# A change to a kernel

A Trainium2 kernel in raw Bass. Each change is traced through the code before it is run; then its result is given, and at the end why.

## The inputs

From the reference program:

~~~python
kernel_name = 'mk_decoder_preln_d2_seqx_r4_66af73'
~~~

The reference program's inputs, by name, type and shape:

~~~text
x: float32 [4, 512, 256]
ctx_1024: float32 [4, 512, 256]
L0_attn_W_attn: float32 [768, 256]
L0_attn_b_attn: float32 [768]
L0_attn_W_proj: float32 [256, 256]
L0_attn_b_proj: float32 [256]
L0_ffn_router_w: float32 [8, 256]
L0_ffn_experts_bias: float32 [8]
L0_ffn_w1: float32 [8, 256, 512]
L0_ffn_w3: float32 [8, 256, 512]
L0_ffn_w2: float32 [8, 512, 256]
L0_ffn_sw1: float32 [1, 256, 512]
L0_ffn_sw3: float32 [1, 256, 512]
L0_ffn_sw2: float32 [1, 512, 256]
L1_attn_W_qkv: float32 [768, 256]
L1_attn_b_qkv: float32 [768]
L1_attn_W_out: float32 [256, 256]
L1_attn_b_out: float32 [256]
L1_xattn_Wq: float32 [256, 256]
L1_xattn_bq: float32 [256]
L1_xattn_Wkv: float32 [256, 512]
L1_xattn_bkv: float32 [512]
L1_xattn_Wo: float32 [256, 256]
L1_xattn_bo: float32 [256]
L1_ffn_gate_w: float32 [8, 256]
L1_ffn_w1: float32 [8, 1024, 256]
L1_ffn_w2: float32 [8, 256, 1024]
L1_ffn_w3: float32 [8, 1024, 256]
~~~

## The kernel

This version passes the check below. Parts that the changes do not touch are left out, as marked.

~~~python
from contextlib import ExitStack
import numpy as np
import concourse.bass as bass
from concourse import mybir
F32 = mybir.dt.float32
F32R = mybir.dt.float32r
BF16 = mybir.dt.bfloat16
I32 = mybir.dt.int32
U32 = mybir.dt.uint32
ALU = mybir.AluOpType
ACT = mybir.ActivationFunctionType
AX = mybir.AxisListType
P = 128
B, T, D = 4, 512, 256
NT = T // P
CC = D // P
H, HD = 16, 16
GH = 4
NG = H // GH
# ... lines 20 to 23 left out
class Steps:
    def __init__(self, sem, per):
        self.sem, self.per = sem, per
    def begin(self, eng):
        eng.sem_inc(self.sem, self.per)
    def count(self, b, step):
        return (b + 1) * self.per + step + 1
    def wait(self, eng, b, step):
        eng.wait_ge(self.sem, self.count(b, step))
def wait_all(eng, *waits):
    values = [s.count(b, step) for s, b, step in waits]
    for v in values:
        eng.compute_val(v)
    for (s, _, _), v in zip(waits, values):
        eng.wait_ge(s.sem, v)
def batch_body(eng, nb, body):
    with eng.Fori(0, nb - 1) as b:
        body(b, b + 1)
    body(nb - 1, None)
def attention_slot(b, g, nxt, prev, kind):
# ... lines 44 to 46 left out
    rows = (b, g + 1) if g < 3 else (nxt, 0)
# ... lines 48 to 55 left out
        if nxt is not None and j in rests:
# ... lines 57 to 87 left out
        if nxt is not None and j in preps:
# ... lines 89 to 125 left out
def run_attention(eng, kind, do, at_turn=None):
    def steps(schedule):
        for kind, b, g, j in schedule:
            if kind in do:
                do[kind](b, g, j)
    def slots(b, nxt, after):
        for g in range(1, NG):
            steps(attention_slot(b, g, nxt, b, kind))
        if nxt is not None:
            steps(attention_slot(nxt, 0, after, b, kind))
    steps(attention_prologue(kind))
    steps(attention_slot(0, 0, 1, None, kind))
    with eng.Fori(0, B - 2) as b:
# ... lines 139 to 141 left out
    if at_turn:
        at_turn(B - 2)
    slots(B - 2, B - 1, None)
    slots(B - 1, None, None)
    steps(attention_tail(B - 1, kind))
def attention(nc, tag, x, const, w, kind):
    cross, causal = kind == "cross", kind == "causal"
    with ExitStack() as ctx:
        def sb(name, shape, dt=F32):
            return ctx.enter_context(nc.sbuf_tensor(f"{tag}_sb_{name}", shape, dt))
        def ps(name, shape, dt=F32):
            return ctx.enter_context(nc.psum_tensor(f"{tag}_{name}", shape, dt))
# ... lines 154 to 156 left out
        def steps(name, per):
            return Steps(sem(name), per)
        sems = []
        ctx.callback(nc.all_engine_barrier)
        ctx.callback(nc.clear_and_free_semaphores, sems)
        wqkv = sb("wqkv", [P, CC, 3 * D])
        wout = sb("wout", [P, NG, D])
        bqk = sb("bqk", [P, 2 * CC])
        bv = sb("bv", [1 if cross else P, D])
        bo = sb("bo", [1, D]) if cross else None
        stats = sb("stats", [P, NT, 6])
        mv = sb("mv", [P, NT, 2])
        rstd = sb("rstd", [P, 2, NT])
        xn = sb("xn", [P, NT, D])
        xnT = sb("xnT", [P, CC, T])
        ctxT = sb("ctxT", [P, CC, T]) if cross else None
# ... lines 173 to 177 left out
        v = sb("v", [P, B, NT, D])
# ... lines 179 to 203 left out
        ln_stats = steps("ln_stats", 2 * NT)
        ln_rstd = steps("ln_rstd", 2)
        xn_done = steps("xn_done", NT)
# ... lines 207 to 226 left out
        x_added = steps("x_added", 2 * NG)
# ... lines 228 to 238 left out
        def stacks_wait(eng, b, i):
            if isinstance(b, int) and b == 0:
                return
            for g in (2 * (i % 2), 2 * (i % 2) + 1):
                eng.wait_ge(*((stacked[g], b * 12 * 16) if i < 2 else (kstacked[g], b * 6 * 16)))
# ... lines 244 to 247 left out
        block = ctx.enter_context(nc.Block())
        @block.sync
        def _(sp):
# ... lines 251 to 253 left out
            sp.dma_start(bv[:, :], w["bv"] if cross else w["bv"].to_broadcast([P, D])).then_inc(w_in, 16)
            if cross:
                sp.dma_start(bo[:, :], w["bo"]).then_inc(w_in, 16)
            def context_in(b, *_):
                m_ready.wait(sp, b - 1, 7)
                sp.dma_start(ctxT[:, :, :], w["ctxT"][bass.ds(b, 1)].rearrange("o (c p) t -> p (o c) t", p=P)
                             ).then_inc(ctx_in, 16)
            def stack(b, g, _):
                hg = g // 2
                wait_all(sp, (hi_done, b, hg), (lo_done, b, hg), (s_ready, b - 1, 8 * g + 7))
                for p in (2 * g, 2 * g + 1):
                    r = 32 * (p % 4)
                    for e in range(2):
                        for blk, part in enumerate((hi, lo, hi)):
                            at = 32 * blk + 16 * e
                            sp.dma_start(qst[e][at:at + 16, p, :].bitcast(F32),
                                         part[r + 16 * e:r + 16 * e + 16, hg, :].bitcast(F32)
                                         ).then_inc(stacked[g], 16)
            def rows(b, g, _):
# ... lines 273 to 278 left out
            run_attention(sp, kind, {"STACK": stack} | ({"LN1": context_in} if cross else {"M": rows}))
        @block.gpsimd
        def _(pool):
            ln_rstd.begin(pool)
            k_free.begin(pool)
            if not cross:
                vaug_done.begin(pool)
            def ln(b, *_):
                ln_stats.wait(pool, b, 2 * NT - 1)
                xn_done.wait(pool, b - 1, NT - 1)
                pool.tensor_tensor(rstd[:, 0, :], mv[:, :, 1], const["eps"][:, :], ALU.add).then_inc(ln_rstd.sem, 1)
                ln_rstd.wait(pool, b, 0)
                pool.tensor_tensor(rstd[:, 1, :], rstd[:, 0, :], const["minus_half"][:, :], ALU.pow
                                   ).then_inc(ln_rstd.sem, 1)
# ... lines 293 to 301 left out
            def stack(b, g, _):
# ... lines 303 to 307 left out
                for p in (2 * g, 2 * g + 1):
                    r = 32 * (p % 4)
                    for blk, part in enumerate((hi, hi, lo)):
                        pool.dma_start(kst[32 * blk:32 * blk + 32, p, :].bitcast(F32),
                                       part[r:r + 32, 2 + hg, :].bitcast(F32)).then_inc(kstacked[g], 16)
            def v_group(b, g, _):
# ... lines 314 to 317 left out
                src = v[:, bass.ds(b, 1), :, :]
# ... lines 319 to 326 left out
        def _(dve):
            for s in (ln_stats, xn_done, m_dve, lo_done, a_max, z_read, rz_wide, o_normed, x_added,
                      ) + ((kmax_done, rz_done, vaug_done) if cross else ()):
                s.begin(dve)
            def ln(b, *_):
                if causal and isinstance(b, int) and b == 1:
                    dve.wait_ge(const["x_in"], 16)
                ln_stats.wait(dve, b - 1, 2 * NT - 1)
                for t in range(NT):
                    dve.bn_stats(stats[:, t, :], x[:, bass.ds(b * NT + t, 1), :]).then_inc(ln_stats.sem, 1)
                ln_stats.wait(dve, b, NT - 1)
                ln_rstd.wait(dve, b - 1, 1)
                xn_done.wait(dve, b - 1, NT - 1)
                dve.memset(nothing[:, :], 0.0)
                for t in range(NT):
                    dve.bn_aggr(mv[:, t, :], stats[:, t, :]).then_inc(ln_stats.sem, 1)
            def normal(b, *_):
                ln_stats.wait(dve, b, 2 * NT - 1)
                ln_rstd.wait(dve, b, 1)
                m_ready.wait(dve, b - 1, 1)
                for t in range(NT):
                    dve.tensor_scalar(xn[:, t, :], x[:, bass.ds(b * NT + t, 1), :], mv[:, t, 0:1],
                                      rstd[:, 1, t:t + 1], ALU.subtract, ALU.mult).then_inc(xn_done.sem, 1)
# ... lines 350 to 368 left out
            def rest(b, use, _):
                i = use - 2
                hi_done.wait(dve, b, i)
                m_dve.wait(dve, b, i)
                stacks_wait(dve, b, i)
                dve.tensor_tensor(lo[:, i, :], qk[:, i, :], hi[:, i, :].bitcast(F32), ALU.subtract
                                  ).then_inc(lo_done.sem, 1)
# ... lines 376 to 393 left out
            def out(b, g, j):
                out_ready.wait(dve, b, 2 * g + j)
                if g:
                    x_added.wait(dve, b, 2 * g + j - 2)
                xs = x[:, bass.ds(b * NT + 2 * j, 2), :]
                dve.tensor_tensor(xs, m_ps[:, :].rearrange("p (t n) -> p t n", n=D), xs, ALU.add
                                  ).then_inc(x_added.sem, 1)
# ... lines 401 to 406 left out
            def scale_v(b, g, kt):
# ... lines 408 to 416 left out
                dve.tensor_tensor(vaug[:, kt, GH * g:GH * g + GH, 0:HD],
                                  v[:, bass.ds(b, 1), kt, GH * HD * g:GH * HD * (g + 1)].rearrange(
# ... lines 419 to 421 left out
            do = {"LN1": ln, "LN2": normal, "PREP": prep, "LO": rest, "OUT": out}
# ... lines 423 to 428 left out
        def _(act):
            for s in (m_act, row_read, hi_done, exp_done, o_copied):
                s.begin(act)
            def prep(b, use, _):
                m_ready.wait(act, b, use) if not 2 <= use < 6 else None
                if use < 2:
                    act.activation(xnT[:, use, :], m_ps[:, :], ACT.Copy).then_inc(m_act.sem, 1)
                elif use < 6:
# ... lines 437 to 440 left out
                    act.activation(hi[:, i, :], qk[:, i, :], ACT.Copy).then_inc(hi_done.sem, 1)
                else:
                    t = 2 * (use - 6)
                    act.activation(v[:, bass.ds(b, 1), t:t + 2, :].rearrange("p o t n -> p (o t) n"),
                                   m_ps[:, :].rearrange("p (t n) -> p t n", n=D), ACT.Copy
                                   ).then_inc(m_act.sem, 1)
            def negate_rows(b, g, _):
                row_ready.wait(act, b, g)
                act.activation(mT[:, g, :], m_ps[0:GH, :], ACT.Copy, scale=-1.0).then_inc(row_read.sem, 1)
# ... lines 450 to 464 left out
            def copy_o(b, g, _):
                pv_done.wait(act, b, NT * g + NT - 1)
                out_ready.wait(act, b, 2 * g - 1)
                act.activation(o[:, :], o_ps[:, :], ACT.Copy).then_inc(o_copied.sem, 1)
# ... lines 469 to 471 left out
        def _(pe):
            for s in (m_ready, row_ready, a_ready, s_ready, pv_done, z_ready, rz_ready, out_ready):
                s.begin(pe)
            m_reader = [None]
            def take_m(steps, b, step):
# ... lines 477 to 479 left out
                m_reader[0] = (steps, b, step)
            def at_turn(b):
                m_reader[0] = (m_dve, b + 1, 1)
            def prep(b, use, _):
                reader, step = reads_m(use)
                take_m(reader, b, step)
                if use < 2:
                    xn_done.wait(pe, b, NT - 1)
# ... lines 488 to 490 left out
                elif use < 6:
# ... lines 492 to 497 left out
                    src = ctxT if cross and i >= 2 else xnT
                    for c in range(CC):
                        ins = pe.matmul(m_ps[:, :], wqkv[:, c, i * P:(i + 1) * P], src[:, c, :],
                                        start=c == 0, stop=c == CC - 1)
                else:
                    src = ctxT if cross else xnT
                    for t in (2 * (use - 6), 2 * (use - 6) + 1):
                        at = m_ps[:, (t % 2) * D:(t % 2 + 1) * D]
                        if cross:
                            pe.matmul(at, const["ones"][0:1, 0:P], bv[:, :], start=True, stop=False)
                        for c in range(CC):
                            ins = pe.matmul(at, src[:, c, t * P:(t + 1) * P], wqkv[:, c, 2 * D:3 * D],
                                            start=not cross and c == 0, stop=c == CC - 1)
                ins.then_inc(m_ready.sem, 1)
            def scores_by_query(b, g, u):
# ... lines 513 to 518 left out
                at = a_ps[:, u % 2, 0:last]
                ins = pe.matmul(at, qst[h % 2][0:96, h // 2, qt * P:(qt + 1) * P], kst[0:96, h // 2, 0:last],
                                start=True, stop=not causal)
                if causal:
                    ins = pe.matmul(at[:, qt * P:last], const["ident_b"][:, :], const["mask_q"][:, :],
# ... lines 524 to 531 left out
            def scores_by_key(b, g, j):
# ... lines 533 to 539 left out
                c0, rows = first_col(kt), 96 if cross else 97
                for e in range(2):
                    at = scores[buffer_of(n)][:, e, c0:T]
                    ins = pe.matmul(at, kst[0:rows, p, kt * P:(kt + 1) * P], qst[e][0:rows, p, c0:T],
                                    start=True, stop=not causal)
                    if causal:
                        ins = pe.matmul(at[:, 0:P], const["ident_b"][:, :], const["mask_k"][:, :],
# ... lines 547 to 574 left out
                                    const["ident"][:, :],
                                    start=True, stop=True)
                ins.then_inc(rz_ready.sem, 1)
            def project(b, g, j):
                (o_copied if cross else o_normed).wait(pe, b, g)
                take_m(x_added, b, 2 * g + j)
                for t in (2 * j, 2 * j + 1):
                    at = m_ps[:, (t % 2) * D:(t % 2 + 1) * D]
                    biased = cross and g == 0
                    if biased:
                        pe.matmul(at, const["ones"][0:1, 0:P], bo[:, :], start=True, stop=False)
                    ins = pe.matmul(at, o[:, t * P:(t + 1) * P], wout[:, g, :], start=not biased, stop=True)
                ins.then_inc(out_ready.sem, 1)
            do = {"PREP": prep, "S": scores_by_key, "PV": probs_v, "OUT": project}
            if not cross:
                do |= {"A": scores_by_query, "M": max_rows, "Z": sums, "N": spread}
            run_attention(pe, kind, do, at_turn)
def load_constants(nc, ctx, x, inputs):
    const = {}
    def sb(name, shape, dt=F32):
        const[name] = ctx.enter_context(nc.sbuf_tensor(f"const_{name}", shape, dt))
        return const[name]
    ident, sums_of, rope, ones = sb("ident", [P, P]), sb("sums_of", [P, GH]), sb("rope", [P, T]), sb("ones", [P, P])
    minus_half, eps = sb("minus_half", [P, NT]), sb("eps", [P, NT])
    masks = sb("masks", [P, 2, P])
    iota = sb("iota", [P, 32])
    before = sb("before", [P, P])
    zeros = sb("zeros", [P, D])
    for name in ("rows", "outs"):
        const[name + "_dram"] = nc.dram_tensor(name + "_dram", (NBLK * BLK, D), F32, kind="Internal").ap()
    ident_b, mask_q, mask_k, before_b, ones_b = (sb(n, [P, P], BF16) for n in (
        "ident_b", "mask_q", "mask_k", "before_b", "ones_b"))
    const["x_in"] = ctx.enter_context(nc.semaphore("x_in"))
    const["rows_zeroed"] = ctx.enter_context(nc.semaphore("rows_zeroed"))
    loaded = ctx.enter_context(nc.semaphore("const_loaded"))
    made = ctx.enter_context(nc.semaphore("const_made"))
    with nc.Block() as block:
        @block.sync
        def _(sp):
            xs = inputs["x"].rearrange("b (t p) d -> p (b t) d", p=P)
            sp.dma_start(x[:, 0:NT, :], xs[:, 0:NT, :]).then_inc(loaded, 16)
            sp.dma_start(ident[:, :], inputs["ident"]).then_inc(loaded, 16)
            sp.dma_start(sums_of[:, :], inputs["sums_of"]).then_inc(loaded, 16)
            sp.dma_start(rope[:, :], inputs["rope"]).then_inc(loaded, 16)
            sp.dma_start(masks[:, :, :], inputs["masks"]).then_inc(loaded, 16)
            sp.dma_start(iota[:, :], inputs["iota"]).then_inc(loaded, 16)
            sp.dma_start(before[:, :], inputs["before"]).then_inc(loaded, 16)
            sp.dma_start(x[:, NT:, :], xs[:, NT:, :]).then_inc(const["x_in"], 16)
        @block.vector
        def _(dve):
            dve.memset(zeros[:, :], 0.0).then_inc(made, 1)
            dve.memset(ones[:, :], 1.0).then_inc(made, 1)
            dve.memset(minus_half[:, :], -0.5).then_inc(made, 1)
            dve.memset(eps[:, :], EPS).then_inc(made, 1)
            dve.wait_ge(loaded, 7 * 16)
            dve.tensor_copy(ident_b[:, :], ident[:, :]).then_inc(made, 1)
            dve.tensor_copy(mask_q[:, :], masks[:, 0, :]).then_inc(made, 1)
            dve.tensor_copy(mask_k[:, :], masks[:, 1, :]).then_inc(made, 1)
            dve.tensor_copy(before_b[:, :], before[:, :]).then_inc(made, 1)
            dve.memset(ones_b[:, :], 1.0).then_inc(made, 1)
            dve.wait_ge(made, 9)
    return const
def geglu(nc, tag, x, const, w):
    with ExitStack() as ctx:
        def sb(name, shape, dt=F32):
            return ctx.enter_context(nc.sbuf_tensor(f"{tag}_sb_{name}", shape, dt))
        def ps(name, shape, dt=F32):
            return ctx.enter_context(nc.psum_tensor(f"{tag}_{name}", shape, dt))
        def steps(name, per):
            return Steps(ctx.enter_context(nc.semaphore(f"{tag}_{name}")), per)
        FC = T // P
        stats = sb("stats", [P, NT, 6])
# ... lines 647 to 657 stand in the diff
        y_ps = ps("y_ps", [P, 2, 2, D])
        ctxT_in = ctx.enter_context(nc.semaphore(f"{tag}_ctxT_in"))
        ctxN_in = ctx.enter_context(nc.semaphore(f"{tag}_ctxN_in"))
        ln_stats = steps("ln_stats", 2 * NT)
        ln_rstd = steps("ln_rstd", 2)
# ... lines 663 to 668 stand in the diff
        y_ready = steps("y_ready", 2)
        x_added = steps("x_added", 2)
        block = ctx.enter_context(nc.Block())
        def run(eng, do):
# ... lines 673 to 734 stand in the diff
                s.begin(pe)
            def transpose(b):
                xn_done.wait(pe, b, NT - 1)
                for c in range(CC):
                    t_read.wait(pe, b - 1, c)
                    for t in range(NT):
# ... lines 741 to 764 stand in the diff
    ln_stats.wait(pool, b, 2 * NT - 1)
    xn_done.wait(pool, b - 1, NT - 1)
    pool.tensor_tensor(rstd[:, 0, :], mv[:, :, 1], const["eps"][:, :], ALU.add).then_inc(ln_rstd.sem, 1)
    ln_rstd.wait(pool, b, 0)
    pool.tensor_tensor(rstd[:, 1, :], rstd[:, 0, :], const["minus_half"][:, :], ALU.pow).then_inc(ln_rstd.sem, 1)
def normalise(dve, b, x, stats, mv, rstd, xn, nothing, ln_stats, ln_rstd, xn_done, xn_read, last_read):
    ln_stats.wait(dve, b - 1, 2 * NT - 1)
    for t in range(NT):
        dve.bn_stats(stats[:, t, :], x[:, bass.ds(b * NT + t, 1), :]).then_inc(ln_stats.sem, 1)
    ln_stats.wait(dve, b, NT - 1)
    ln_rstd.wait(dve, b - 1, 1)
    xn_done.wait(dve, b - 1, NT - 1)
    dve.memset(nothing[:, :], 0.0)
    for t in range(NT):
        dve.bn_aggr(mv[:, t, :], stats[:, t, :]).then_inc(ln_stats.sem, 1)
    ln_stats.wait(dve, b, 2 * NT - 1)
    ln_rstd.wait(dve, b, 1)
    if xn_read is not None:
        xn_read.wait(dve, b - 1, last_read)
    for t in range(NT):
        dve.tensor_scalar(xn[:, t, :], x[:, bass.ds(b * NT + t, 1), :], mv[:, t, 0:1],
                          rstd[:, 1, t:t + 1], ALU.subtract, ALU.mult).then_inc(xn_done.sem, 1)
E, TOP = 8, 2
BLK = 256
NTILE = B * NT
GATHER = 4
NBLK = (B * T * TOP - E) // BLK + E
def moe(nc, tag, x, const, w, width, phi, shared, out=None):
    FC = width // P
    with ExitStack() as ctx:
        def sb(name, shape, dt=F32):
            return ctx.enter_context(nc.sbuf_tensor(f"{tag}_sb_{name}", shape, dt))
        def sem(name):
            return ctx.enter_context(nc.semaphore(f"{tag}_{name}"))
        xn = sb("xn", [P, B, NT, D])
        weight = [sb(f"weight{k}", [P, NTILE]) for k in range(TOP)]
        place = [sb(f"place{k}", [P, NTILE], U32) for k in range(TOP)]
        block_expert = sb("block_expert", [P, NBLK], I32)
        n2 = 2 if FC == 4 else 1
        raw13, raw2 = sb("raw13", [P, 2, CC, width]), sb("raw2", [P, n2, FC, D])
        hi1, lo1, hi3, lo3 = (sb(n, [P, 2, CC, width], F32R) for n in ("hi1", "lo1", "hi3", "lo3"))
        hi2, lo2 = (sb(n, [P, n2, FC, D], F32R) for n in ("hi2", "lo2"))
        w13_in = [sem(f"w13_in{f}") for f in range(FC // 2)]
        w2_in = [sem(f"w2_in{k}") for k in range(n2)]
        scattered = sem("scattered")
        def load_w13(sp, e, f):
            cols = slice(2 * f * P, (2 * f + 2) * P)
            for n, name in enumerate(("w1", "w3")):
                sp.dma_start(raw13[:, n, :, cols],
                             w[name][bass.ds(e, 1), :, cols].rearrange("o (c p) f -> p (o c) f", p=P)
                             ).then_inc(w13_in[f], 16)
        def load_w2(sp, k, e):
            sp.dma_start(raw2[:, k % n2, :, :], w["w2"][bass.ds(e, 1)].rearrange("o (c p) d -> p (o c) d", p=P)
                         ).then_inc(w2_in[k % n2], 16)
        buffers = (raw13, raw2, (hi1, lo1), (hi3, lo3), (hi2, lo2), w13_in, w2_in)
        with ExitStack() as early:
            xnT = early.enter_context(nc.sbuf_tensor(f"{tag}_sb_xnT", [P, CC, B * T], F32))
            routing(nc, tag, x, const, w, phi, shared, xn, xnT, weight, place, block_expert, load_w13, load_w2)
            if shared:
                experts(nc, tag + "s", x, const, FC, xnT, buffers, scatter=(xn, place, scattered),
                        first=(block_expert, load_w13, load_w2))
        experts(nc, tag, x, const, FC, None, buffers, scatter=(xn, place, scattered),
                routed=(weight, block_expert, load_w13, load_w2, shared), out=out)
def routing(nc, tag, x, const, w, phi, shared, xn, xnT, weight, place, block_expert, load_w13, load_w2):
    with ExitStack() as ctx:
        def sb(name, shape, dt=F32):
            return ctx.enter_context(nc.sbuf_tensor(f"{tag}_sb_{name}", shape, dt))
        def ps(name, shape):
            return ctx.enter_context(nc.psum_tensor(f"{tag}_{name}", shape, F32))
        def sem(name):
            return ctx.enter_context(nc.semaphore(f"{tag}_{name}"))
        stats = sb("stats", [P, NT, 6])
        mv = sb("mv", [P, NT, 2])
        rstd = sb("rstd", [P, 2, NT])
        nothing = sb("nothing", [P, 1])
        router = sb("router", [P, CC, E])
# ... lines 841 to 844 left out
        c1 = {n: sb(n, [P, NTILE]) for n in ("m1", "m2", "first", "ex", "den", "at")}
# ... lines 846 to 849 left out
        t_ps = ps("t_ps", [P, CC, T])
# ... lines 851 to 853 left out
        ln_stats = Steps(sem("ln_stats"), 2 * NT)
        ln_rstd = Steps(sem("ln_rstd"), 2)
        xn_done = Steps(sem("xn_done"), NT)
        t_ready = Steps(sem("t_ready"), CC)
        t_read = Steps(sem("t_read"), CC)
# ... lines 859 to 864 left out
        block = ctx.enter_context(nc.Block())
        @block.sync
        def _(sp):
            sp.dma_start(router[:, :, :], w["router"].rearrange("(c p) e -> p c e", p=P)).then_inc(router_in, 16)
            sp.dma_start(rbias[:, :], w["router_bias"].to_broadcast([P, E])).then_inc(router_in, 16)
            if shared:
# ... lines 871 to 873 left out
                sp.dma_start(const["rows_dram"].rearrange("(n p) d -> p n d", p=P),
                             const["zeros"][:, :].unsqueeze(1).to_broadcast([P, NBLK * BLK // P, D])
                             ).then_inc(const["rows_zeroed"], 16)
        @block.gpsimd
        def _(pool):
            ln_rstd.begin(pool)
            for b in range(B):
                inverse_deviation(pool, b, mv, rstd, const, ln_stats, ln_rstd, xn_done)
        @block.scalar
        def _(act):
            t_read.begin(act)
            for b in range(B):
                for c in range(CC):
                    t_ready.wait(act, b, c)
                    act.activation(xnT[:, c, b * T:(b + 1) * T], t_ps[:, c, :], ACT.Copy).then_inc(t_read.sem, 1)
            if phi:
                for k, name in enumerate(("df", "l2")):
# ... lines 891 to 896 left out
        def _(pe):
            t_ready.begin(pe)
            def logits(b):
                for c in range(CC):
                    t_read.wait(pe, b, c)
                for tile in range(b * NT, (b + 1) * NT):
                    for c in range(CC):
                        ins = pe.matmul(l_ps[:, tile, :], xnT[:, c, tile * P:(tile + 1) * P], router[:, c, :],
                                        start=c == 0, stop=c == CC - 1)
                ins.then_inc(logits_ready, 1)
            for b in range(B):
                xn_done.wait(pe, b, NT - 1)
                for c in range(CC):
                    t_read.wait(pe, b - 1, c)
                    for t in range(NT):
                        ins = pe.transpose(t_ps[:, c, t * P:(t + 1) * P], xn[:, b, t, c * P:(c + 1) * P],
                                           const["ident"][:, :])
                    ins.then_inc(t_ready.sem, 1)
# ... lines 915 to 918 left out
            logits(B - 1)
# ... lines 920 to 929 left out
        def _(dve):
            for s in (ln_stats, xn_done):
                s.begin(dve)
            for b in range(B):
                normalise(dve, b, x, stats, mv, rstd, xn[:, b, :, :], nothing, ln_stats, ln_rstd, xn_done,
                          None, None)
            dve.wait_ge(logits_ready, B)
            dve.wait_ge(router_in, 32)
            step = [0]
            def then(ins):
                step[0] += 1
                ins.then_inc(routed, 1)
                dve.wait_ge(routed, step[0])
            top_two(dve, then, step, const, l_ps, rbias, both, r, c1, weight, phi, route_exp, chosen)
# ... lines 944 to 949 left out
def top_two(dve, then, step, const, l_ps, rbias, both, r, c1, weight, phi, route_exp, chosen):
# ... lines 951 to 962 left out
    def unmasked_sum(m, ex, drop, out, nexp):
# ... lines 964 to 966 left out
        then(dve.tensor_tensor(full(keep), wide(c1[m]), full(lg), ALU.subtract))
        then(dve.scalar_tensor_tensor(full(keep), full(ab), 0.02, full(keep), ALU.mult, ALU.is_ge))
        if drop is not None:
            then(dve.scalar_tensor_tensor(full(keep), full(drop), 0.0, full(keep), ALU.is_equal, ALU.mult))
        then(dve.tensor_tensor(full(ex), full(lg), wide(c1[m]), ALU.subtract))
        then(dve.tensor_scalar(full(ex), full(ex), 0.0, None, ALU.min))
        assert step[0] == PHI_EXP[nexp - 1], step[0]
# ... lines 974 to 986 left out
    else:
        then(dve.tensor_tensor(c1["ex"][:, :], c1["m2"][:, :], c1["m1"][:, :], ALU.subtract))
        assert step[0] == TOP2_EXP
# ... lines 990 to 993 left out
def placement(dve, then, const, rank_ps, count_ps, r, c1, c8, c88, ends, expert_f, place, block_expert):
    iota = const["iota"]
    fills, before = c88["fills"], c88["before"]
# ... lines 997 to 1009 left out
    for k in range(TOP):
        then(dve.tensor_tensor(r["mine"][:, :, :], r["row"][:, :, :], r[f"oh{k}"][:, :, :], ALU.mult))
        then(dve.tensor_reduce(c1["at"][:, :], r["mine"][:, :, :], AX.X, ALU.add))
        then(dve.tensor_copy(place[k][:, :], c1["at"][:, :]))
# ... lines 1014 to 1018 left out
def run_blocks(eng, nblk, nf, do):
    def step(kind, i, k, f=0):
        if kind in do:
            do[kind](i, k, f)
    def chunks(i, k, f, ahead):
        step("G", i, k, f)
        h_first = nf > 2 and f == nf - 1
        if h_first:
            step("H", i, k, f)
        if ahead:
            step("W", i, k + 1, f)
        if nf == 2:
            step("V", i, k, f)
        if not h_first:
            step("H", i, k, f)
    def body(i, k, after):
        for f in range(2, nf):
            chunks(i, k, f, after >= 1)
        for t in range(BLK // P):
            if after:
                chunks(i, k + 1, t, after >= 2)
            if t == 0 and after >= 2:
                step("T", i, k + 2)
            step("Y", i, k, t)
        if after and nf > 2:
            for f in range(nf):
                step("V", i, k + 1, f)
    for kind in ("T", "C") if do.get("rows first") else ("C", "T"):
        step(kind, 0, 0)
    for f in range(2):
        chunks(0, 0, f, True)
        if f == 0:
            step("T", 0, 1)
    turns = (nblk - 2) // 2
    with eng.Fori(0, turns) as i:
        body(i, 0, 2)
        body(i, 1, 2)
    for n in range(2 * turns, nblk):
        body(turns, n - 2 * turns, min(2, nblk - 1 - n))
def experts(nc, tag, x, const, FC, xnT, buffers, scatter, routed=None, out=None, first=None):
    NF = FC // 2
    nblk = NBLK if routed else B * T // BLK
# ... lines 1061 to 1064 left out
    with ExitStack() as ctx:
        def sb(name, shape, dt=F32):
            return ctx.enter_context(nc.sbuf_tensor(f"{tag}_sb_x{name}", shape, dt))
        def ps(name, shape):
            return ctx.enter_context(nc.psum_tensor(f"{tag}_x{name}", shape, F32))
        def sem(name):
            return ctx.enter_context(nc.semaphore(f"{tag}_x{name}"))
        silu = sb("silu", [P, 2, 2 * BLK])
        h = sb("h", [P, 2, 2 * BLK])
        h_hi = sb("h_hi", [P, 2, FC, BLK], F32R)
        h_lo = sb("h_lo", [P, 2, FC, BLK], F32R)
        rows_hi = sb("rows_hi", [P, 2, CC, BLK], F32R)
        rows_lo = sb("rows_lo", [P, 2, CC, BLK], F32R)
        if routed:
            rows = sb("rows", [P, 2, BLK // P, D])
            y = sb("y", [P, 2, BLK // P, D])
            back = [xn[:, :, :, :].rearrange("p b t d -> p (b t) d")]
            if 2 * CC * FC * P >= NTILE * D:
                back.append(raw13[:, :, :, :].rearrange("p n c f -> p (n c f)").rearrange("p (t d) -> p t d", d=D))
            else:
                back.append(sb("back", [P, NTILE, D])[:, :, :])
            t_ps = ps("t_ps", [P, 2, CC, BLK])
        g_ps = ps("g_ps", [P, 2, 2, 2 * BLK])
        y_ps = ps("y_ps", [P, 2, BLK // P, D])
        if routed:
# ... lines 1090 to 1095 left out
            t_ready = Steps(sem("t_ready"), 2)
# ... lines 1097 to 1102 left out
        g_ready = Steps(sem("g_ready"), 2 * NF)
# ... lines 1104 to 1106 left out
        h_done = Steps(sem("h_done"), 2 * NF)
        y_ready = Steps(sem("y_ready"), 2)
        y_read = Steps(sem("y_read"), 2)
        block = ctx.enter_context(nc.Block())
# ... lines 1111 to 1113 left out
        def _(sp):
# ... lines 1115 to 1123 left out
            def expert(i, k):
                return sp.value_load(block_expert[0:1, bass.ds(i * 2 + k, 1)], min_val=0, max_val=E - 1)
            def load_rows(i, k):
                sp.dma_start(rows[:, k % 2, :, :], const["rows_dram"][bass.ds((i * 2 + k) * BLK, BLK), :].rearrange(
# ... lines 1128 to 1132 left out
            def ahead(i, k, after):
# ... lines 1134 to 1144 left out
                if after >= 4:
                    wait_all(sp, (t_ready, i, k + 2))
# ... lines 1147 to 1151 left out
                sp.dma_start(const["outs_dram"][bass.ds((i * 2 + k) * BLK, BLK), :].rearrange("(t p) d -> p t d", p=P),
# ... lines 1153 to 1170 left out
            t_ready.wait(sp, 0, 0)
# ... lines 1172 to 1175 left out
            t_ready.wait(sp, 0, 1)
# ... lines 1177 to 1188 left out
            if out is not None:
                for b in range(B):
# ... lines 1191 to 1193 left out
                sp.wait_ge(out_stored, B * 16)
        @block.gpsimd
        def _(pool):
            if scatter_here:
                pool.wait_ge(const["rows_zeroed"], 16)
                for tile in range(NTILE):
                    for k in range(TOP):
                        pool.indirect_dma_start(const["rows_dram"], bass.IndirectOffsetOnAxis(
                            ap=place[k][:, tile:tile + 1], axis=0), xn[:, tile // NT, tile % NT, :], None
                            ).then_inc(scattered, 16)
            if routed:
                for k in range(2):
                    pool.wait_ge(stored[k], ((nblk + 1 - k) // 2 + 1) * 16)
                for tile in range(NTILE):
                    for k in range(TOP):
                        pool.indirect_dma_start(back[k][:, tile, :], None, const["outs_dram"],
                                                bass.IndirectOffsetOnAxis(ap=place[k][:, tile:tile + 1], axis=0)
# ... lines 1211 to 1218 left out
        def _(act):
            for s in (rows_split, w13_split, w2_split, g_silu, h_split):
                s.begin(act)
            def rows_of(i, k, _):
                if routed:
                    t_ready.wait(act, i, k)
                g_ready.wait(act, i, (k - 1) * NF - 1)
                rows_done.wait(act, i, k - 2)
                src = t_ps[:, k % 2, :, :] if routed else xnT[:, :, bass.ds((i * 2 + k) * BLK, BLK)]
                act.activation(rows_hi[:, k % 2, :, :], src, ACT.Copy).then_inc(rows_split.sem, 1)
            def split_w13(i, k, f):
                act.wait_ge(w13_in[f], loads(i, k) * 32)
                g_ready.wait(act, i, (k - 2) * NF + f)
                for n, hi in enumerate((hi1, hi3)):
                    ins = act.activation(two_chunks(hi, k % 2, f), two_chunks(raw13, n, f), ACT.Copy)
                ins.then_inc(w13_split.sem, 1)
            def split_w2(i, k, f):
                act.wait_ge(w2_in[k % n2], w2_loads(i, k) * 16)
                y_ready.wait(act, i, k - n2)
                act.activation(hi2[:, k % n2, 2 * f:2 * f + 2, :], raw2[:, k % n2, 2 * f:2 * f + 2, :],
                               ACT.Copy).then_inc(w2_split.sem, 1)
# ... lines 1240 to 1245 left out
            def gate(i, k, f):
                m = k * NF + f
                g_ready.wait(act, i, m)
                h_made.wait(act, i, m - 2)
                act.activation(silu[:, f % 2, :], g_ps[:, f % 2, 0, :], ACT.Silu).then_inc(g_silu.sem, 1)
            def split_h(i, k, f):
                m = k * NF + f
                h_made.wait(act, i, m)
                y_ready.wait(act, i, k - 2)
                act.activation(h_hi[:, k % 2, 2 * f:2 * f + 2, :].rearrange("p c n -> p (c n)"), h[:, f % 2, :],
                               ACT.Copy).then_inc(h_split.sem, 1)
            run_blocks(act, nblk, NF, {"C": prepare, "G": gate, "H": split_h, "T": rows_of}
                       | ({"W": split_w13, "V": split_w2} if routed else {"rows first": True}))
        @block.vector
        def _(dve):
            for s in (rows_done, w13_done, w2_done, h_made, h_done, y_read):
                s.begin(dve)
            def rows_of(i, k, _):
                rows_split.wait(dve, i, k)
                src = t_ps[:, k % 2, :, :] if routed else xnT[:, :, bass.ds((i * 2 + k) * BLK, BLK)]
                dve.tensor_tensor(rows_lo[:, k % 2, :, :], src, rows_hi[:, k % 2, :, :].bitcast(F32), ALU.subtract
                                  ).then_inc(rows_done.sem, 1)
            def rest_w13(i, k, f):
                w13_split.wait(dve, i, k * NF + f)
                for n, (hi, lo) in enumerate(((hi1, lo1), (hi3, lo3))):
                    ins = dve.tensor_tensor(two_chunks(lo, k % 2, f), two_chunks(raw13, n, f),
                                            two_chunks(hi, k % 2, f).bitcast(F32), ALU.subtract)
                ins.then_inc(w13_done.sem, 1)
            def rest_w2(i, k, f):
                w2_split.wait(dve, i, k * NF + f)
                dve.tensor_tensor(lo2[:, k % n2, 2 * f:2 * f + 2, :], raw2[:, k % n2, 2 * f:2 * f + 2, :],
                                  hi2[:, k % n2, 2 * f:2 * f + 2, :].bitcast(F32), ALU.subtract
# ... lines 1278 to 1284 left out
            def hidden(i, k, f):
                m = k * NF + f
                g_silu.wait(dve, i, m)
                h_done.wait(dve, i, m - 2)
                dve.tensor_tensor(h[:, f % 2, :], g_ps[:, f % 2, 1, :], silu[:, f % 2, :], ALU.mult
                                  ).then_inc(h_made.sem, 1)
            def rest_h(i, k, f):
                m = k * NF + f
                h_split.wait(dve, i, m)
                y_ready.wait(dve, i, k - 2)
                at = (slice(None), k % 2, slice(2 * f, 2 * f + 2), slice(None))
                dve.tensor_tensor(h_lo[at].rearrange("p c n -> p (c n)"), h[:, f % 2, :],
                                  h_hi[at].bitcast(F32).rearrange("p c n -> p (c n)"), ALU.subtract
                                  ).then_inc(h_done.sem, 1)
            def output(i, k, t):
                if t < BLK // P - 1:
                    return
                y_ready.wait(dve, i, k)
                if routed:
                    dve.wait_ge(stored[k % 2], (i + k // 2 + 1) * 16)
                    ins = dve.tensor_copy(y[:, k % 2, :, :], y_ps[:, k % 2, :, :])
                else:
                    xs = x[:, bass.ds(i * 4 + 2 * k, 2), :]
                    ins = dve.tensor_tensor(xs, y_ps[:, k % 2, :, :], xs, ALU.add)
# ... lines 1309 to 1322 left out
        def _(pe):
            for s in (g_ready, y_ready) + ((t_ready,) if routed else ()):
                s.begin(pe)
            def transpose(i, k, _):
# ... lines 1327 to 1332 left out
                ins.then_inc(t_ready.sem, 1)
            def three_passes(at, chunks):
                passes = [(s[a], m[b]) for s, m in chunks for a, b in ((0, 0), (1, 0), (0, 1))]
                for n, (s, m) in enumerate(passes):
                    ins = pe.matmul(at, s, m, start=n == 0, stop=n == len(passes) - 1)
                return ins
            def hidden(i, k, f):
# ... lines 1340 to 1348 left out
                for half, (hi, lo) in enumerate(((hi1, lo1), (hi3, lo3))):
                    for j in range(2):
                        cols = slice((2 * f + j) * P, (2 * f + j + 1) * P)
# ... lines 1352 to 1354 left out
                ins.then_inc(g_ready.sem, 1)
            def output(i, k, t):
                buf2 = k % n2 if routed else 0
                if t == 0:
# ... lines 1359 to 1362 left out
                    h_done.wait(pe, i, k * NF + NF - 1)
# ... lines 1364 to 1368 left out
                if t == BLK // P - 1:
                    ins.then_inc(y_ready.sem, 1)
# ... lines 1371 to 1374 left out
        const = load_constants(nc, ctx, x, inputs)
# ... lines 1376 to 1389 left out
def layout(i):
    a = {"x": i["x"], "ctx": i["ctx_1024"], "ctxT": i["ctx_1024"].transpose(0, 2, 1)}
    at = np.arange(P)
# ... lines 1393 to 1436 left out
~~~

## The check

Each version is built for the chip and then run in the instruction-level simulator with its race detector on. The run must end, and the outputs must be finite and agree with the reference within bounds. A version can fail by a data race, a semaphore race, a deadlock, NaN or inf, wrong values, a read of memory that it has not written, or a refusal by the build. The simulator fills memory that was never written with NaN and refuses most reads of bytes that still belong to an earlier tile.

## Change 1, to the kernel above

~~~diff
--- before.py
+++ after.py
@@ -647,11 +647,14 @@
         mv = sb("mv", [P, NT, 2])
         rstd = sb("rstd", [P, 2, NT])
         xn = sb("xn", [P, NT, D])
-        xnT = sb("xnT", [P, CC, T])
-        ctxT = sb("ctxT", [P, CC, T])
-        ctxN = sb("ctxN", [P, FC, D])
+        xnT_hi, xnT_lo = (sb(n, [P, CC, T], F32R) for n in ("xnT_hi", "xnT_lo"))
+        ctxT = sb("ctxT", [P, 2, CC, T])
+        ctxN = sb("ctxN", [P, 2, FC, D])
+        ctxT_hi, ctxT_lo = (sb(n, [P, 2, CC, T], F32R) for n in ("ctxT_hi", "ctxT_lo"))
+        ctxN_hi, ctxN_lo = (sb(n, [P, 2, FC, D], F32R) for n in ("ctxN_hi", "ctxN_lo"))
         gelu = sb("gelu", [P, FC, T])
         h = sb("h", [P, FC, T])
+        h_hi, h_lo = (sb(n, [P, FC, T], F32R) for n in ("h_hi", "h_lo"))
         nothing = sb("nothing", [P, 1])
         t_ps = ps("t_ps", [P, CC, T])
         g_ps = ps("g_ps", [P, FC, T])
@@ -663,6 +666,11 @@
         xn_done = steps("xn_done", NT)
         t_ready = steps("t_ready", CC)
         t_read = steps("t_read", CC)
+        xnT_high = steps("xnT_high", CC)
+        ctx_high = steps("ctx_high", 2)
+        ctx_low = steps("ctx_low", 2)
+        h_high = steps("h_high", FC)
+        h_low = steps("h_low", FC)
         g_ready = steps("g_ready", FC)
         g_gelu = steps("g_gelu", FC)
         h_done = steps("h_done", FC)
@@ -673,62 +681,107 @@
             def step(kind, *at):
                 if kind in do:
                     do[kind](*at)
+            step("IN", 0)
             step("LN", 0)
+            step("IN", 1)
             step("T", 0)
-            def body(b, nxt):
-                step("IN", b)
+            for b in range(B):
                 step("G", b)
-                if nxt is not None:
-                    step("LN", nxt)
+                if b + 2 < B:
+                    step("IN", b + 2)
+                if b + 1 < B:
+                    step("LN", b + 1)
                 step("Y", b, 0)
-                if nxt is not None:
-                    step("T", nxt)
+                if b + 1 < B:
+                    step("T", b + 1)
                 step("Y", b, 1)
-            batch_body(eng, B, body)
         @block.sync
         def _(sp):
             def context_in(b):
-                wait_all(sp, (g_ready, b - 1, FC - 1))
-                sp.dma_start(ctxT[:, :, :], w["ctxT"][bass.ds(b, 1)].rearrange("o (c p) t -> p (o c) t", p=P)
+                if b >= 2:
+                    ctx_low.wait(sp, b - 2, 0)
+                sp.dma_start(ctxT[:, b % 2, :, :], w["ctxT"][b].rearrange("(c p) t -> p c t", p=P)
                              ).then_inc(ctxT_in, 16)
-                wait_all(sp, (y_ready, b - 1, 1))
-                sp.dma_start(ctxN[:, :, :], w["ctx"][bass.ds(b, 1)].rearrange("o (c p) d -> p (o c) d", p=P)
+                if b >= 2:
+                    ctx_low.wait(sp, b - 2, 1)
+                sp.dma_start(ctxN[:, b % 2, :, :], w["ctx"][b].rearrange("(c p) d -> p c d", p=P)
                              ).then_inc(ctxN_in, 16)
             run(sp, {"IN": context_in})
         @block.gpsimd
         def _(pool):
-            ln_rstd.begin(pool)
-            run(pool, {"LN": lambda b: inverse_deviation(pool, b, mv, rstd, const, ln_stats, ln_rstd, xn_done)})
+            for s in (ln_rstd, ctx_high, ctx_low):
+                s.begin(pool)
+            def split(b):
+                k = b % 2
+                pool.wait_ge(ctxT_in, (b + 1) * 16)
+                if b >= 2:
+                    g_ready.wait(pool, b - 2, FC - 1)
+                pool.tensor_copy(ctxT_hi[:, k, :, :], ctxT[:, k, :, :]).then_inc(ctx_high.sem, 1)
+                ctx_high.wait(pool, b, 0)
+                pool.tensor_tensor(ctxT_lo[:, k, :, :], ctxT[:, k, :, :], ctxT_hi[:, k, :, :].bitcast(F32),
+                                   ALU.subtract).then_inc(ctx_low.sem, 1)
+                pool.wait_ge(ctxN_in, (b + 1) * 16)
+                if b >= 2:
+                    y_ready.wait(pool, b - 2, 1)
+                pool.tensor_copy(ctxN_hi[:, k, :, :], ctxN[:, k, :, :]).then_inc(ctx_high.sem, 1)
+                ctx_high.wait(pool, b, 1)
+                pool.tensor_tensor(ctxN_lo[:, k, :, :], ctxN[:, k, :, :], ctxN_hi[:, k, :, :].bitcast(F32),
+                                   ALU.subtract).then_inc(ctx_low.sem, 1)
+            run(pool, {"LN": lambda b: inverse_deviation(pool, b, mv, rstd, const, ln_stats, ln_rstd, xn_done),
+                       "Y": lambda b, j: split(b + 2) if j == 1 and b + 2 < B else None,
+                       "IN": lambda b: split(b) if b < 2 else None})
         @block.vector
         def _(dve):
-            for s in (ln_stats, xn_done, t_read, h_done, x_added):
+            for s in (ln_stats, xn_done, t_read, h_done, h_low, x_added):
                 s.begin(dve)
+            def rest(b, f):
+                h_high.wait(dve, b, f)
+                dve.tensor_tensor(h_lo[:, f, :], h[:, f, :], h_hi[:, f, :].bitcast(F32), ALU.subtract
+                                  ).then_inc(h_low.sem, 1)
             def gate(b):
                 for f in range(FC):
                     g_gelu.wait(dve, b, f)
+                    h_low.wait(dve, b - 1, f)
                     y_ready.wait(dve, b - 1, 1)
                     dve.tensor_tensor(h[:, f, :], g_ps[:, f, :], gelu[:, f, :], ALU.mult).then_inc(h_done.sem, 1)
+                    if f:
+                        rest(b, f - 1)
+                rest(b, FC - 1)
             def add(b, j):
                 y_ready.wait(dve, b, j)
                 xs = x[:, bass.ds(b * NT + 2 * j, 2), :]
                 dve.tensor_tensor(xs, y_ps[:, j, :, :], xs, ALU.add).then_inc(x_added.sem, 1)
             def transposed(b):
                 for c in range(CC):
-                    t_ready.wait(dve, b, c)
-                    g_ready.wait(dve, b - 1, FC - 1)
-                    dve.tensor_copy(xnT[:, c, :], t_ps[:, c, :]).then_inc(t_read.sem, 1)
+                    xnT_high.wait(dve, b, c)
+                    dve.tensor_tensor(xnT_lo[:, c, :], t_ps[:, c, :], xnT_hi[:, c, :].bitcast(F32), ALU.subtract
+                                      ).then_inc(t_read.sem, 1)
             run(dve, {"LN": lambda b: normalise(dve, b, x, stats, mv, rstd, xn, nothing, ln_stats, ln_rstd,
                                                 xn_done, t_ready, CC - 1),
                       "T": transposed, "G": gate, "Y": add})
         @block.scalar
         def _(act):
-            g_gelu.begin(act)
+            for s in (g_gelu, xnT_high, h_high):
+                s.begin(act)
+            def high(b, f):
+                h_done.wait(act, b, f)
+                y_ready.wait(act, b - 1, 1)
+                act.activation(h_hi[:, f, :], h[:, f, :], ACT.Copy).then_inc(h_high.sem, 1)
             def gate(b):
                 for f in range(FC):
                     g_ready.wait(act, b, f)
                     h_done.wait(act, b - 1, f)
                     act.activation(gelu[:, f, :], g_ps[:, f, :], ACT.Gelu_apprx_tanh).then_inc(g_gelu.sem, 1)
-            run(act, {"G": gate})
+                    if f:
+                        high(b, f - 1)
+                high(b, FC - 1)
+            def transposed(b):
+                for c in range(CC):
+                    t_ready.wait(act, b, c)
+                    g_ready.wait(act, b - 1, FC - 1)
+                    t_read.wait(act, b - 1, c)
+                    act.activation(xnT_hi[:, c, :], t_ps[:, c, :], ACT.Copy).then_inc(xnT_high.sem, 1)
+            run(act, {"G": gate, "T": transposed})
         @block.tensor
         def _(pe):
             for s in (t_ready, g_ready, y_ready):
@@ -741,24 +794,30 @@
                         ins = pe.transpose(t_ps[:, c, t * P:(t + 1) * P], xn[:, t, c * P:(c + 1) * P],
                                            const["ident"][:, :])
                     ins.then_inc(t_ready.sem, 1)
+            def three_passes(at, chunks):
+                passes = [(s[a], m[b]) for s, m in chunks for a, b in ((0, 0), (1, 0), (0, 1))]
+                for n, (s, m) in enumerate(passes):
+                    ins = pe.matmul(at, s, m, start=n == 0, stop=n == len(passes) - 1)
+                return ins
             def hidden(b):
-                pe.wait_ge(ctxT_in, (b + 1) * 16)
+                ctx_low.wait(pe, b, 0)
                 t_read.wait(pe, b, CC - 1)
                 for f in range(FC):
                     h_done.wait(pe, b - 1, f)
-                    for c in range(CC):
-                        ins = pe.matmul(g_ps[:, f, :], ctxT[:, c, f * P:(f + 1) * P], xnT[:, c, :],
-                                        start=c == 0, stop=c == CC - 1)
-                    ins.then_inc(g_ready.sem, 1)
+                    cols = slice(f * P, (f + 1) * P)
+                    three_passes(g_ps[:, f, :], [((ctxT_hi[:, b % 2, c, cols], ctxT_lo[:, b % 2, c, cols]),
+                                                  (xnT_hi[:, c, :], xnT_lo[:, c, :])) for c in range(CC)]
+                                 ).then_inc(g_ready.sem, 1)
             def output(b, j):
                 if j == 0:
-                    pe.wait_ge(ctxN_in, (b + 1) * 16)
-                    h_done.wait(pe, b, FC - 1)
+                    ctx_low.wait(pe, b, 1)
+                    h_low.wait(pe, b, FC - 1)
                 x_added.wait(pe, b - 1, j)
                 for t in range(2):
-                    for f in range(FC):
-                        ins = pe.matmul(y_ps[:, j, t, :], h[:, f, (2 * j + t) * P:(2 * j + t + 1) * P],
-                                        ctxN[:, f, :], start=f == 0, stop=f == FC - 1)
+                    rows = slice((2 * j + t) * P, (2 * j + t + 1) * P)
+                    ins = three_passes(y_ps[:, j, t, :], [((h_hi[:, f, rows], h_lo[:, f, rows]),
+                                                           (ctxN_hi[:, b % 2, f, :], ctxN_lo[:, b % 2, f, :]))
+                                                          for f in range(FC)])
                 ins.then_inc(y_ready.sem, 1)
             run(pe, {"T": transpose, "G": hidden, "Y": output})
 def inverse_deviation(pool, b, mv, rstd, const, ln_stats, ln_rstd, xn_done):
~~~

### Trace

1. Hunks, in order.
 - Buffers: `xnT` becomes `xnT_hi`/`xnT_lo` (F32R). `ctxT` and `ctxN` gain a two-slot dimension, with hi/lo copies `[P, 2, ...]`. `h_hi`/`h_lo` are added. PSUM is unchanged.
 - Semaphores: `xnT_high`, `ctx_high`, `ctx_low`, `h_high`, `h_low` are added.
 - `run`: an unrolled loop over b with `IN 0`, `IN 1` up front and `IN b+2` after `G b`.
 - sync: `context_in` writes slot b % 2. Its waits on `g_ready`/`y_ready` are replaced by `ctx_low` of b-2, only for b >= 2.
 - gpsimd: `split(b)` makes the hi/lo copies of both contexts.
 - vector: `rest` and a new `transposed`, plus an `h_low` wait in `gate`.
 - scalar: `high` and `transposed`.
 - tensor: three matmuls per chunk; waits move from the DMA semaphores and `h_done` to `ctx_low` and `h_low`.

2. Space. Per partition with FC = 4, CC = 2: xn 4 KiB, xnT pair 8, ctxT 8, ctxN 8, their pairs 16 + 16, gelu 8, h 8, h pair 16. That is about 92 KiB. `x` adds 16 KiB and the constants about 7 KiB. The limit near 208 KiB is far off. PSUM is t_ps 2 banks, g_ps 4, y_ps 2: eight in all, as before.

3. Operand legality. `split` runs on GpSimd with SBUF operands only, so the no-PSUM rule is kept. PSUM reads of `t_ps` and `g_ps` are on ScalarE and VectorE. The vector subtract has one PSUM input, `t_ps`, and one SBUF input. The F32R outputs are read as F32 by `bitcast` in the subtract, and as F32R by the matmuls. How GpSimd rounds into F32R is not stated by the Trainium skill, so that point stays uncertain.

4. Does the engine order deadlock? Pool: split0, LN0, split1, LN1, split2, LN2, split3, LN3. PE: T0, G0, Y00, T1, Y01, G1, Y10, T2, Y11, G2. split2 waits `g_ready.wait(pool, 0, FC - 1)` and `y_ready.wait(pool, 0, 1)`, met by G0 and Y01. T2 needs LN2, which follows split2, and split2 needs only Y01, earlier on PE. split3 needs G1 and Y11, and PE reaches Y11 after T2, whose LN2 precedes split3. The last trip, LN3 then T3, follows in the same way. SP's IN2 waits `ctx_low(0, 0)`, count 3, reached after begin's 2 plus one increment. No cycle.

5. Gate pipeline. ScalarE does gelu0, gelu1, high0, gelu2, and so on. VectorE does h0, h1, rest0, h2, and so on. high0 needs h_done 0, and h0 comes after gelu0 only. h1 needs gelu1, which precedes high0. rest0 needs high0. At the end `high(b, FC - 1)` needs h3, and `rest(b, FC - 1)` needs that high. Closed.

6. Overwrites of `h`, `h_hi`, `h_lo`. For b = 1, `h_low.wait(dve, b - 1, f)` covers both readers of `h`, since rest(0, f) itself waited for `h_high`. `h_hi` is written after `y_ready.wait(act, b - 1, 1)`, so PE has finished Y. `h_lo` is written after `h_high` of the same b, which carries that order. PE's `h_low.wait(pe, b, FC - 1)` then covers both halves.

7. Overwrites of `xnT`. ScalarE waits `g_ready(b-1, FC-1)` and `t_read(b-1, c)` before `xnT_hi`, so both PE and the old subtract are done. `xnT_lo` follows `xnT_high`. ScalarE reads bank c of `t_ps`, then VectorE reads the same bank only after the increment. The two can overlap only on different banks. The next transpose into bank c waits `t_read.wait(pe, b - 1, c)`, now incremented after both reads. Closed.

8. g_ps and y_ps. PE rewrites `g_ps[:, f]` after `h_done(b-1, f)`, which follows the gelu read. Each `three_passes` group finishes before the next one starts in the same bank (t = 0 then t = 1 of `y_ps[:, j]`), so the second start clears only the bits of a finished group.

9. Context slots as data. IN2 overwrites `ctxT` slot 0 after `ctx_low.wait(sp, b - 2, 0)`, by which time both pool reads are complete. The hi/lo slot 0 is rewritten in split2 after G0 and Y01 are complete. The slots themselves are protected.

10. Context semaphores. The loads carry `.then_inc(ctxT_in, 16)` and `.then_inc(ctxN_in, 16)`, one semaphore per stream and not per slot. Previously load b of `ctxT` waited for `g_ready` of b-1, which implied that PE had passed `ctxT_in >= b*16`; only one load was in flight per semaphore. Is that still so? For b = 0 and b = 1 the guards `if b >= 2:` skip every wait, and SP has no "LN" handler. So SP issues ctxT(0), ctxN(0), ctxT(1), ctxN(1) back to back, and two DMAs are in flight on `ctxT_in`, two on `ctxN_in`.

11. The wait on them is `pool.wait_ge(ctxT_in, (b + 1) * 16)`, which is 16 for b = 0. The value 16 can be made of, say, 10 engine increments of load 0 and 6 of load 1. The Trainium skill's DMA page states that two DMAs in flight sharing one semaphore let the wait pass before the first has fully landed, and that completion is not FIFO per issuing engine. Could anything order load 1 after pool's wait? SP waits on nothing before it, so no line does. The same holds for `ctxN_in` at 16.

12. Later trips. IN2 waits for `ctx_low(0, 0)`, which says nothing of load 1; ctxT(2) can be in flight with ctxT(1) while pool waits for 32. IN3 waits for `ctx_low(1, ...)`, so load 1 has landed, but load 2 may be open while pool waits for 48. The fault recurs.

13. Weighing. Steps 4 to 9 close the compute side; the GpSimd rounding of step 3 is the lesser doubt. The first fault is met in split(0): `ctxT_in >= 16` can be met by increments of either of two unordered loads. It is a structural fault of the semaphore, and the same premature pass would make the copy of `ctxT` slot 0 unordered with its load. The forecast is a semaphore race on `ctxT_in`.

Verdict before the run: it fails with a semaphore race (chance of passing: 9 in 100).

### Result

The version failed with a semaphore race.

~~~text
SemaphoreRace: Pool (I-4384) waits for semaphore $104 l0g_ctxT_in >= 16, which can be met by SP (I-4366) (incremented it to 16) and also by SP (I-4368) (incremented it to 32): on hardware the wait may pass after either.
~~~

## Trying a fix

Steps 10 to 12 found it. I-4384 is Pool's `ctxT_in >= 16` in `split(0)`; SP's unordered I-4366 and I-4368 raise it to 16 and 32. A repair needs one semaphore per slot, for `ctxN_in` too, keeping both loads in flight.

~~~diff
--- before.py
+++ after.py
@@ -660,6 +660,6 @@
         g_ps = ps("g_ps", [P, FC, T])
         y_ps = ps("y_ps", [P, 2, 2, D])
-        ctxT_in = ctx.enter_context(nc.semaphore(f"{tag}_ctxT_in"))
-        ctxN_in = ctx.enter_context(nc.semaphore(f"{tag}_ctxN_in"))
+        ctxT_in = [ctx.enter_context(nc.semaphore(f"{tag}_ctxT_in{k}")) for k in range(2)]
+        ctxN_in = [ctx.enter_context(nc.semaphore(f"{tag}_ctxN_in{k}")) for k in range(2)]
         ln_stats = steps("ln_stats", 2 * NT)
         ln_rstd = steps("ln_rstd", 2)
@@ -702,9 +702,9 @@
                     ctx_low.wait(sp, b - 2, 0)
                 sp.dma_start(ctxT[:, b % 2, :, :], w["ctxT"][b].rearrange("(c p) t -> p c t", p=P)
-                             ).then_inc(ctxT_in, 16)
+                             ).then_inc(ctxT_in[b % 2], 16)
                 if b >= 2:
                     ctx_low.wait(sp, b - 2, 1)
                 sp.dma_start(ctxN[:, b % 2, :, :], w["ctx"][b].rearrange("(c p) d -> p c d", p=P)
-                             ).then_inc(ctxN_in, 16)
+                             ).then_inc(ctxN_in[b % 2], 16)
             run(sp, {"IN": context_in})
         @block.gpsimd
@@ -714,5 +714,5 @@
             def split(b):
                 k = b % 2
-                pool.wait_ge(ctxT_in, (b + 1) * 16)
+                pool.wait_ge(ctxT_in[k], (b // 2 + 1) * 16)
                 if b >= 2:
                     g_ready.wait(pool, b - 2, FC - 1)
@@ -721,5 +721,5 @@
                 pool.tensor_tensor(ctxT_lo[:, k, :, :], ctxT[:, k, :, :], ctxT_hi[:, k, :, :].bitcast(F32),
                                    ALU.subtract).then_inc(ctx_low.sem, 1)
-                pool.wait_ge(ctxN_in, (b + 1) * 16)
+                pool.wait_ge(ctxN_in[k], (b // 2 + 1) * 16)
                 if b >= 2:
                     y_ready.wait(pool, b - 2, 1)
~~~

Each slot's semaphore counts 16 for b = 0 or 1 and 32 for b = 2 or 3. SP issues load b only after `ctx_low` of b - 2, which follows Pool's wait for that load, so no slot has two open loads. Two more semaphores per call are needed. The main doubt is a fault hidden until now, above all the values GpSimd writes into F32R; the order of the engines looks closed, so a pass is likely. Chance of passing: 85 in 100.

The patched version passed the check.

The pass confirms that one semaphore per slot removes the race and that no second fault was hidden, GpSimd's writes into F32R included, so far as the build and the simulator show; the patched version was not run on a chip. The patch cures the fault and gives up no overlap: both slots' loads may still be in flight together. `ctxN_in` was mended in the same try, and no run tested that half alone.

## Why change 1 failed

The deciding rule is in both the message and the Trainium skill's DMA page: two DMAs in flight on one semaphore can fill the count before the first has landed. A chip could thus split a partly stale `ctxT` slot.

Before the change, `wait_all(sp, (g_ready, b - 1, FC - 1))` followed PE's own wait on the previous load, and `y_ready` did the same for `ctxN`.

The trace in hindsight. The forecast was right. Steps 10 and 11 decided it, and step 12 rightly extends it to the later trips: IN3 waits for `ctx_low` count 5, which leaves load 2 open. One clause of step 12 is false: that count does not show that load 1 has landed, because Pool's wait for 32 can itself be filled in part by load 2, as the same step says. The conclusion that the fault recurs stands. Step 3's doubt about GpSimd writing F32R is settled for the build and the simulator, since the patched version keeps those instructions; on a chip it is not run. The space, queue-order and overwrite arguments of steps 2 and 4 to 9 agree with that pass.

To carry over. When a load is double-buffered by dropping the wait that held back the next one, check whether two DMAs can now be in flight on one semaphore while a consumer waits for the count of the first alone. A wait for the full count of all the loads in flight is safe, as in `dve.wait_ge(loaded, 7 * 16)`. To keep both loads in flight and still wait for each alone, give each slot its own semaphore, with the target counted per slot. The slot's next load must then be ordered after the consumer's wait, or after the increments that this wait counted.
